# A change to a kernel

A Trainium2 kernel in Tile for eight cores. Each change is traced through the code before it is run; then its result is given, and at the end why.

## The inputs

From the reference program:

~~~python
kernel_name = 'mk_adaln_d1_jaxref_r8_3d26af'
~~~

The reference program's inputs, by name, type and shape, before any split over the cores:

~~~text
L0_attn_x: bfloat16 [32, 256, 128]
L0_attn_wq: bfloat16 [128, 8, 128]
L0_attn_wk: bfloat16 [128, 8, 128]
L0_attn_wv: bfloat16 [128, 8, 128]
L0_attn_wo: bfloat16 [8, 128, 128]
L0_ffn_Wr: bfloat16 [128, 8]
L0_ffn_br: bfloat16 [8]
L0_ffn_W1: bfloat16 [8, 128, 512]
L0_ffn_b1: bfloat16 [8, 512]
L0_ffn_W2: bfloat16 [8, 512, 128]
L0_ffn_b2: bfloat16 [8, 128]
L0_c: bfloat16 [32, 128]
L0_wmod: bfloat16 [128, 768]
~~~

## The kernel

This version passes the check below.

~~~python
import numpy as np
import ml_dtypes
import concourse.bass as bass
from concourse import mybir
BF = mybir.dt.bfloat16
F32 = mybir.dt.float32
ACT = mybir.ActivationFunctionType
ALU = mybir.AluOpType
AX = mybir.AxisListType
NB = 4
H = 8
EPS_LN = 1e-5
EPS_QK = 128 * 1e-6
RM_POOL = 1
def input_shard_spec():
    ax = ("core_a", "core_b", "hbm")
    return {"L0_attn_x": (ax, None, None), "L0_c": (ax, None)}
def P8(h):
    return 512 * (h % 2) + 128 * (h // 2)
def P4(h):
    return 512 * (h % 2) + 256 * (h // 2 % 2)
def _consts():
    pos = np.arange(256, dtype=np.float64)[None, :]
    freq = 1250.0 ** (-np.arange(64, dtype=np.float64) / 64)[:, None]
    rad = pos * freq
    cos = np.tile(np.cos(rad), (2, 1))
    sin = np.tile(np.sin(rad), (2, 1))
    ident = np.eye(128)
    i = np.arange(128)
    neg = np.where(i[None, :] > i[:, None], -1e30, 0.0)
    half = np.zeros((128, 2))
    half[:64, 0] = 1
    half[64:, 1] = 1
    ones = np.ones((128, 128))
    big = np.concatenate([cos, sin, ident, neg, ones, half], axis=1)
    sel = np.zeros((8, 8, 128))
    for h in range(8):
        sel[h, h, :] = 1
    sel16 = np.zeros((16, 8, 128))
    for k in range(8):
        for a in range(2):
            sel16[2 * k + a, k, 64 * a : 64 * a + 64] = 1
    both = np.zeros((16, 2048))
    both[:8, :1024] = sel.reshape(8, 1024)
    both[:, 1024:] = sel16.reshape(16, 1024)
    return big.astype(ml_dtypes.bfloat16), both.astype(ml_dtypes.bfloat16)
def kernel(tc, ins, outs):
    nc = tc.nc
    x_d, c_d = ins["L0_attn_x"], ins["L0_c"]
    out_d = outs[0]
    big_np, sel_np = _consts()
    big_d = nc.inline_tensor(big_np, name="k_big")
    sel_d = nc.inline_tensor(sel_np, name="k_sel")
    CW = big_np.shape[1]
    from contextlib import ExitStack
    with ExitStack() as es:
        cp = es.enter_context(tc.sbuf_pool(name="const", bufs=1))
        wp = es.enter_context(tc.sbuf_pool(name="work", bufs=2))
        pp = es.enter_context(tc.psum_pool(name="ps", bufs=1))
        def ps(tag, name, dt=F32):
            w = 1024 if tag == "big" else 512
            return pp.tile([128, w if dt == F32 else 2 * w], dt, name=name, tag=tag, bufs={"big": 2, "sa": 2, "ssq": 1, "sm": 1}[tag])
        c_sb = cp.tile([4, 128], BF, name="c_sb")
        nc.sync.dma_start(out=c_sb[:], in_=c_d[:, :])
        big = cp.tile([128, CW], BF, name="big")
        nc.scalar.dma_start(out=big[:], in_=big_d[:, :])
        x_sb = cp.tile([128, 8, 128], BF, name="x_sb")
        xs = x_d[:, :, :].rearrange("b (t p) c -> p (b t) c", p=128)
        nc.sync.dma_start(out=x_sb[:, 0:4, :], in_=xs[:, 0:4, :])
        wmod = cp.tile([128, 768], BF, name="wmod")
        nc.sync.dma_start(out=wmod[:], in_=ins["L0_wmod"][:, :])
        wraw = wp.tile([128, 2, 1024], BF, name="wraw", tag="hid", bufs=3)
        nc.sync.dma_start(out=wraw[:, 0, :], in_=ins["L0_attn_wq"][:, :, :].rearrange("m h d -> m (h d)"))
        nc.scalar.dma_start(out=wraw[:, 1, :], in_=ins["L0_attn_wk"][:, :, :].rearrange("m h d -> m (h d)"))
        nc.sync.dma_start(out=x_sb[:, 4:8, :], in_=xs[:, 4:8, :])
        wv = cp.tile([128, 1024], BF, name="wv")
        nc.sync.dma_start(out=wv[:], in_=ins["L0_attn_wv"][:, :, :].rearrange("m h d -> m (h d)"))
        wo = cp.tile([128, 8, 128], BF, name="wo")
        nc.sync.dma_start(out=wo[:], in_=ins["L0_attn_wo"][:, :, :].rearrange("h d m -> d h m"))
        selb = cp.tile([16, 2048], BF, name="selb")
        nc.sync.dma_start(out=selb[:], in_=sel_d[:, :])
        sel = selb[0:8, 0:1024]
        sel16 = selb[:, 1024:2048]
        b1r = cp.tile([32, 128], BF, name="b1r")
        nc.sync.dma_start(out=b1r[:], in_=ins["L0_ffn_b1"][:, :].rearrange("e (t p) -> (e t) p", p=128))
        wr = cp.tile([128, 8], BF, name="wr")
        nc.sync.dma_start(out=wr[:], in_=ins["L0_ffn_Wr"][:, :])
        br = cp.tile([1, 8], BF, name="br")
        nc.sync.dma_start(out=br[:], in_=ins["L0_ffn_br"][None, :])
        b2 = cp.tile([8, 128], BF, name="b2")
        nc.sync.dma_start(out=b2[:], in_=ins["L0_ffn_b2"][:, :])
        w1 = cp.tile([128, 8, 512], BF, name="w1")
        w2 = cp.tile([128, 32, 128], BF, name="w2")
        w1_d = ins["L0_ffn_W1"][:, :, :].rearrange("e c f -> c e f")
        w2_d = ins["L0_ffn_W2"][:, :, :].rearrange("e (t p) c -> p (e t) c", p=128)
        for g in range(2):
            nc.sync.dma_start(out=w1[:, 4 * g : 4 * g + 4, :], in_=w1_d[:, 4 * g : 4 * g + 4, :])
            nc.sync.dma_start(out=w2[:, 16 * g : 16 * g + 16, :], in_=w2_d[:, 16 * g : 16 * g + 16, :])
        cos = big[:, 0:256]
        sin = big[:, 256:512]
        ident = big[:, 512:640]
        neg = big[:, 640:768]
        ones = big[:, 768:896]
        half = big[:, 896:898]
        eps_ln = cp.tile([128, 1], F32, name="eps_ln")
        nc.vector.memset(eps_ln[:], EPS_LN)
        eps_qk = cp.tile([128, 1], F32, name="eps_qk")
        nc.vector.memset(eps_qk[:], EPS_QK)
        NS = mybir.DependencyInfo(mybir.DependencyClass.NoSync, mybir.DependencyReason.DATA)
        phase = {"gate": None, "insts": []}
        def act_t(*args, **kw):
            i = nc.scalar.activation(*args, **kw)
            phase["insts"].append(i.ins)
            if phase["gate"] is not None:
                tc.add_manual_dep(i.ins, phase["gate"].name, NS, reason="table phase")
            return i
        def table_phase(name):
            g = nc.scalar.preload_act_table_set(name)
            for i in phase["insts"]:
                tc.add_manual_dep(g.ins, i.name, NS, reason="table phase")
            if phase["gate"] is not None:
                tc.add_manual_dep(g.ins, phase["gate"].name, NS, reason="table phase")
            phase["gate"], phase["insts"] = g.ins, []
        table_phase("natural_log_exp_and_others")
        th = cp.tile([4, 128], F32, name="th")
        nc.vector.tensor_scalar_max(th[:], c_sb[:], -80.0)
        act_t(th[:], th[:], ACT.Exp, scale=-1.0)
        nc.vector.tensor_scalar_add(th[:], th[:], 1.0)
        nc.vector.reciprocal(th[:], th[:])
        silb = cp.tile([4, 128], BF, name="silb")
        nc.vector.tensor_tensor(silb[:], th[:], c_sb[:], op=ALU.mult)
        psc = ps("sm", "psc", BF)
        nc.tensor.transpose(psc[:, 0:4], silb[:], ident[0:4, 0:4])
        sT = cp.tile([128, 4], BF, name="sT")
        nc.vector.tensor_copy(sT[:], psc[:, 0:4])
        psm = ps("sm", "psm")
        for j in range(6):
            nc.tensor.matmul(psm[:, 4 * j : 4 * j + 4], lhsT=wmod[:, 128 * j : 128 * j + 128], rhs=sT[:], start=True, stop=True)
        modT = cp.tile([128, 6, 4], F32, name="modT")
        nc.vector.tensor_copy(modT[:].rearrange("p a b -> p (a b)"), psm[:, 0:24])
        for j in (1, 4):
            nc.vector.tensor_scalar_add(modT[:, j, :], modT[:, j, :], 1.0)
        wqk = cp.tile([128, 2, 4, 2, 2, 64], BF, name="wqk")
        for s in range(2):
            src = wraw[:, s, :].rearrange("m (p a e f) -> m e p a f", p=4, a=2, e=2)
            for e in range(2):
                nc.gpsimd.tensor_copy(wqk[:, s, :, e, :, :], src[:, e])
        wvo = cp.tile([128, 1024], BF, name="wvo")
        gate = cp.tile([128, 2, 4, 128], F32, name="gate")
        b1T = cp.tile([128, 32], F32, name="b1T")
        def setup2():
            psv = ps("sa", "psv", BF)
            for h in range(8):
                nc.tensor.transpose(psv[:, 128 * h : 128 * h + 128], wv[:, 128 * h : 128 * h + 128], ident)
            wvT = wp.tile([128, 8, 128], BF, name="wvT", tag="ow", bufs=3)
            nc.vector.tensor_copy(wvT[:].rearrange("p h m -> p (h m)"), psv[:])
            yield
            psw = ps("big", "psw")
            for h in range(8):
                nc.tensor.matmul(psw[:, 128 * h : 128 * h + 128], lhsT=wvT[:, h, :], rhs=wo[:, h, :], start=True, stop=True)
            nc.scalar.copy(wvo[:], psw[:])
            yield
            g = cp.tile([128, 2, 4], F32, name="g_c")
            gn = cp.tile([128, 2, 4], F32, name="g_n")
            gm = cp.tile([128, 2, 4], F32, name="g_m")
            src = modT[:, 2:6:3, :]
            nc.vector.tensor_scalar_max(g[:], src, 0.25)
            nc.vector.tensor_scalar_min(gn[:], src, -0.25)
            nc.vector.tensor_scalar(gm[:], src, 0.0, None, op0=ALU.is_ge)
            nc.vector.tensor_tensor(g[:], g[:], gn[:], op=ALU.subtract)
            nc.vector.tensor_tensor(g[:], g[:], gm[:], op=ALU.mult)
            nc.vector.tensor_tensor(g[:], g[:], gn[:], op=ALU.add)
            ghi = cp.tile([128, 2, 4], BF, name="g_hi")
            nc.vector.tensor_copy(ghi[:], g[:])
            glo = cp.tile([128, 2, 4], BF, name="g_lo")
            nc.vector.tensor_tensor(glo[:], g[:], ghi[:], op=ALU.subtract)
            yield
            psg = ps("big", "psg")
            for j in range(2):
                for b in range(4):
                    for n, part in enumerate((ghi, glo)):
                        nc.tensor.matmul(
                            psg[:, j * 512 + b * 128 : j * 512 + b * 128 + 128],
                            lhsT=part[:, j, b : b + 1].to_broadcast([128, 128]),
                            rhs=ident,
                            start=(n == 0),
                            stop=(n == 1),
                        )
            nc.scalar.copy(gate[:].rearrange("p g b c -> p (g b c)"), psg[:])
            yield
            psb = ps("sm", "psb", BF)
            nc.tensor.transpose(psb[:, 0:32], b1r[:], ident[0:32, 0:32])
            nc.vector.tensor_copy(b1T[:], psb[:, 0:32])
            yield
        def norm_stats(src, n, name, newton=False):
            st = wp.tile([128, n, 6], F32, name=name + "_st")
            ag = wp.tile([128, n, 2], F32, name=name + "_ag")
            for t in range(n):
                nc.vector.bn_stats(st[:, t, :], src(t))
                nc.vector.bn_aggr(ag[:, t, :], st[:, t, :])
            ln = wp.tile([128, n], F32, name=name + "_ln")
            rs = wp.tile([128, n], F32, name=name + "_rs")
            if newton:
                rsqrt_dve(rs[:], ag[:, :, 1], n, EPS_LN)
            else:
                act_t(ln[:], ag[:, :, 1], ACT.Ln, bias=eps_ln[:])
                act_t(rs[:], ln[:], ACT.Exp, scale=-0.5)
            return ag, rs
        def norm_T(src, ag, rs, t0, b, jscale, jbias, dst, tag, pt):
            xn = wp.tile([128, 2, 128], BF, name="xn", tag=tag)
            for t in range(2):
                nc.vector.tensor_scalar(xn[:, t, :], src(t), ag[:, t0 + t, 0:1], rs[:, t0 + t : t0 + t + 1], op0=ALU.subtract, op1=ALU.mult)
            pst = ps(pt, "psT", BF)
            for t in range(2):
                nc.tensor.transpose(pst[:, 128 * t : 128 * t + 128], xn[:, t, :], ident)
            nc.vector.tensor_scalar(
                dst, pst[:, 0:256], modT[:, jscale, b : b + 1], modT[:, jbias, b : b + 1], op0=ALU.mult, op1=ALU.add
            )
        def rsqrt_dve(dst, src, n, eps):
            I32 = mybir.dt.int32
            xe = wp.tile([128, n], F32, name="nw_x", tag="nw_x%d" % n)
            nc.vector.tensor_scalar_add(xe[:], src, eps)
            hb = wp.tile([128, n], I32, name="nw_h", tag="nw_h%d" % n)
            nc.vector.tensor_scalar(hb[:], xe[:].bitcast(I32), 1, None, op0=ALU.logical_shift_right)
            y = wp.tile([128, n], F32, name="nw_y", tag="nw_y%d" % n)
            nc.vector.tensor_scalar(y[:].bitcast(I32), hb[:], -1.0, float(0x5F3759DF), op0=ALU.mult, op1=ALU.add)
            t = wp.tile([128, n], F32, name="nw_t", tag="nw_t%d" % n)
            for k in range(2):
                nc.vector.tensor_tensor(t[:], y[:], y[:], op=ALU.mult)
                nc.vector.scalar_tensor_tensor(t[:], xe[:], -0.5, t[:], op0=ALU.mult, op1=ALU.mult)
                nc.vector.scalar_tensor_tensor(dst if k == 1 else y[:], t[:], 1.5, y[:], op0=ALU.add, op1=ALU.mult)
        x1 = cp.tile([128, 8, 128], F32, name="x1")
        h2T = cp.tile([128, 4, 256], BF, name="h2T")
        wgt = cp.tile([128, 8, 8], F32, name="wgt")
        wgtT = cp.tile([8, 8, 128], BF, name="wgtT")
        ag1, rs1 = norm_stats(lambda t: x_sb[:, t, :], 8, "ln1")
        S = [dict() for _ in range(4)]
        def stage_a1(b):
            hT = wp.tile([128, 256], BF, name="hT", bufs=4)
            norm_T(lambda t: x_sb[:, 2 * b + t, :], ag1, rs1, 2 * b, b, 1, 0, hT[:], "xa", "sa")
            yield
            ssq = ps("ssq", "ssq")
            rots, sqs = [], []
            def ssq_mm(p):
                for t in range(2):
                    for s in range(2):
                        col = ((t * 2 + s) * 4 + p) * 2
                        for e in range(2):
                            nc.tensor.matmul(
                                ssq[:, col : col + 2], lhsT=sqs[p][:, s, e, 128 * t : 128 * t + 128], rhs=half, start=(e == 0), stop=(e == 1)
                            )
            for p in range(4):
                raw = wp.tile([128, 2, 2, 256], BF, name="raw", bufs=5)
                sq = wp.tile([128, 2, 2, 256], BF, name="sq", bufs=4)
                for s in range(2):
                    pq = ps("sa", "pq")
                    for e in range(2):
                        nc.tensor.matmul(
                            pq[:, e * 256 : e * 256 + 256], lhsT=wqk[:, s, p, e].rearrange("m a f -> m (a f)"), rhs=hT[:], start=True, stop=True
                        )
                    nc.scalar.copy(raw[:, s].rearrange("p e t -> p (e t)"), pq[:])
                nc.gpsimd.tensor_tensor(sq[:, 0], raw[:, 0], raw[:, 0], op=ALU.mult)
                nc.scalar.activation(sq[:, 1].rearrange("p e t -> p (e t)"), raw[:, 1].rearrange("p e t -> p (e t)"), ACT.Square)
                rv = raw[:].rearrange("p s e t -> p (s e) t")
                cc = wp.tile([128, 4, 256], BF, name="cc")
                ss = wp.tile([128, 4, 256], BF, name="ss")
                nc.vector.tensor_tensor(cc[:], rv, cos.unsqueeze(1).to_broadcast([128, 4, 256]), op=ALU.mult)
                nc.vector.tensor_tensor(ss[:], rv, sin.unsqueeze(1).to_broadcast([128, 4, 256]), op=ALU.mult)
                rot = wp.tile([128, 2, 2, 256], BF, name="rot", bufs=8)
                c4 = cc[:].rearrange("p (s e) t -> p s e t", s=2)
                s4 = ss[:].rearrange("p (s e) t -> p s e t", s=2)
                nc.vector.tensor_tensor(rot[:, :, 0, :], c4[:, :, 0, :], s4[:, :, 1, :], op=ALU.subtract)
                nc.vector.tensor_tensor(rot[:, :, 1, :], c4[:, :, 1, :], s4[:, :, 0, :], op=ALU.add)
                rots.append(rot)
                sqs.append(sq)
                if p > 1:
                    ssq_mm(p - 2)
                yield
            ssq_mm(2)
            ssq_mm(3)
            S[b].update(hT=hT, ssq=ssq, rots=rots)
        def stage_a2(b, newton=False):
            hT, ssq, rots = S[b]["hT"], S[b]["ssq"], S[b]["rots"]
            qk = wp.tile([128, 4, 2, 2, 256], BF, name="qk", bufs=3)
            v = wp.tile([128, 2, 8, 128], BF, name="v", bufs=3)
            S[b].update(qk=qk, v=v)
            r = wp.tile([128, 2, 2, 4, 2], BF, name="r")
            rflat = r[:].rearrange("p t s q a -> p (t s q a)")
            if newton:
                rsqrt_dve(rflat, ssq[:, 0:32], 32, EPS_QK)
            else:
                lnr = wp.tile([128, 32], F32, name="lnr")
                act_t(lnr[:], ssq[:, 0:32], ACT.Ln, bias=eps_qk[:])
                act_t(rflat, lnr[:], ACT.Exp, scale=-0.5)
            def vpart(t):
                for g in range(2):
                    pv = ps("sa", "pv")
                    nc.tensor.matmul(pv[:], lhsT=hT[:, 128 * t : 128 * t + 128], rhs=wvo[:, 512 * g : 512 * g + 512], start=True, stop=True)
                    nc.scalar.copy(v[:, t, 4 * g : 4 * g + 4].rearrange("p h m -> p (h m)"), pv[:])
            vpart(0)
            yield
            prt = ps("sa", "prt", BF)
            for t in range(2):
                nc.tensor.transpose(prt[0:16, 128 * t : 128 * t + 128], r[:, t].rearrange("p s q a -> p (s q a)"), ident)
            rT = wp.tile([16, 256], BF, name="rT")
            nc.vector.tensor_copy(rT[:], prt[0:16, 0:256])
            vpart(1)
            yield
            for p in range(4):
                prb = ps("sa", "prb")
                for s in range(2):
                    k = s * 4 + p
                    nc.tensor.matmul(prb[:, 256 * s : 256 * s + 256], lhsT=sel16[:, 128 * k : 128 * k + 128], rhs=rT[:], start=True, stop=True)
                rb = wp.tile([128, 2, 256], BF, name="rb", bufs=4)
                nc.scalar.copy(rb[:].rearrange("p s t -> p (s t)"), prb[:])
                eng = nc.gpsimd if p < RM_POOL else nc.vector
                eng.tensor_tensor(qk[:, p], rots[p][:], rb[:].unsqueeze(2).to_broadcast([128, 2, 2, 256]), op=ALU.mult)
                yield
        def qs(b, h, e, lo, hi):
            a = 64 * (h % 2)
            return S[b]["qk"][a : a + 64, h // 2, 0, e, lo:hi]
        def ks(b, h, e, lo, hi):
            a = 64 * (h % 2)
            return S[b]["qk"][a : a + 64, h // 2, 1, e, lo:hi]
        def stage_x(b):
            pt0 = wp.tile([128, 8, 256], BF, name="pt0")
            pt1 = wp.tile([128, 8, 128], BF, name="pt1")
            for q in range(2):
                u = ps("big", "w0")
                for e in range(2):
                    for i in range(4):
                        h = 4 * q + i
                        nc.tensor.matmul(u[:, P4(h) : P4(h) + 256], lhsT=ks(b, h, e, 0, 128), rhs=qs(b, h, e, 0, 256), start=(e == 0 and i < 2), stop=(e == 1), skip_group_check=True)
                act_t(pt0[:, 4 * q : 4 * q + 4, :].rearrange("p (k a) j -> p a k j", a=2), u[:].rearrange("p (a k j) -> p a k j", a=2, k=2), ACT.Exp)
                nc.gpsimd.affine_select(
                    out=pt0[:, 4 * q : 4 * q + 4, 0:128], in_=pt0[:, 4 * q : 4 * q + 4, 0:128], compare_op=ALU.is_ge, fill=0.0, base=0, pattern=[[0, 4], [1, 128]], channel_multiplier=-1
                )
                yield
            u = ps("big", "w1")
            for e in range(2):
                for h in range(8):
                    nc.tensor.matmul(u[:, P8(h) : P8(h) + 128], lhsT=ks(b, h, e, 128, 256), rhs=qs(b, h, e, 128, 256), start=(e == 0 and h < 2), stop=(e == 1), skip_group_check=True)
            act_t(pt1[:].rearrange("p (k a) j -> p a k j", a=2), u[:].rearrange("p (a k j) -> p a k j", a=2, k=4), ACT.Exp)
            nc.gpsimd.affine_select(out=pt1[:], in_=pt1[:], compare_op=ALU.is_ge, fill=0.0, base=0, pattern=[[0, 8], [1, 128]], channel_multiplier=-1)
            S[b].update(pt0=pt0, pt1=pt1)
            yield
        def stage_y(b, newton=False):
            v, pt0, pt1 = S[b]["v"], S[b]["pt0"], S[b]["pt1"]
            ows = []
            for t in range(2):
                js = [(pt0[:, :, 128 * t : 128 * t + 128], 0)] + ([(pt1[:], 1)] if t else [])
                pl = ps("sm", "pl")
                po = ps("big", "po")
                for h in range(8):
                    for n, (pt, jt) in enumerate(js):
                        nc.tensor.matmul(pl[:, h : h + 1], lhsT=pt[:, h, :], rhs=ones[:, 0:1], start=(n == 0), stop=(n == len(js) - 1))
                for h in range(8):
                    for n, (pt, jt) in enumerate(js):
                        nc.tensor.matmul(po[:, 128 * h : 128 * h + 128], lhsT=pt[:, h, :], rhs=v[:, jt, h, :], start=(n == 0), stop=(n == len(js) - 1))
                rl = wp.tile([128, 8], F32, name="rl")
                nc.vector.reciprocal(rl[:], pl[:, 0:8])
                ow = wp.tile([128, 8, 128], BF, name="ow", bufs=3)
                nc.vector.tensor_tensor(ow[:], po[:].rearrange("p (h m) -> p h m", h=8), rl[:].unsqueeze(2).to_broadcast([128, 8, 128]), op=ALU.mult)
                ows.append(ow)
                yield
            pa = ps("sm", "pa")
            for t in range(2):
                for h in range(8):
                    nc.tensor.matmul(pa[:, 128 * t : 128 * t + 128], lhsT=ident, rhs=ows[t][:, h, :], start=(h == 0), stop=(h == 7))
            tmp = wp.tile([128, 2, 128], F32, name="atmp")
            nc.vector.tensor_tensor(tmp[:], pa[:, 0:256].rearrange("p (t c) -> p t c", t=2), gate[:, 0, b, :].unsqueeze(1).to_broadcast([128, 2, 128]), op=ALU.mult)
            nc.vector.tensor_tensor(x1[:, 2 * b : 2 * b + 2, :], tmp[:], x_sb[:, 2 * b : 2 * b + 2, :], op=ALU.add)
            yield
            src = lambda t: x1[:, 2 * b + t, :]
            ag, rs = norm_stats(src, 2, "ln2", newton)
            yield
            norm_T(src, ag, rs, 0, b, 4, 3, h2T[:, b, :], "xz", "sm")
            yield
            plg = ps("sm", "plg")
            for t in range(2):
                nc.tensor.matmul(plg[:, 8 * t : 8 * t + 8], lhsT=h2T[:, b, 128 * t : 128 * t + 128], rhs=wr[:], start=True, stop=False)
                nc.tensor.matmul(plg[:, 8 * t : 8 * t + 8], lhsT=ones[0:1, :], rhs=br[:], start=False, stop=True)
            lg = wp.tile([128, 2, 8], F32, name="lg", bufs=4)
            nc.vector.tensor_copy(lg[:].rearrange("p t e -> p (t e)"), plg[:, 0:16])
            S[b].update(lg=lg)
            yield
        def stage_z(b):
            lg = S[b]["lg"]
            top = wp.tile([128, 2, 8], F32, name="top")
            for t in range(2):
                nc.vector.max(top[:, t, :], lg[:, t, :])
            bc = lambda a: a.to_broadcast([128, 2, 8])
            fl = lambda a: a[:].rearrange("p t e -> p (t e)")
            ex = wp.tile([128, 2, 8], F32, name="ex")
            nc.vector.tensor_tensor(ex[:], lg[:], bc(top[:, :, 0:1]), op=ALU.subtract)
            act_t(fl(ex), fl(ex), ACT.Exp)
            mk = wp.tile([128, 2, 8], F32, name="mk")
            nc.vector.tensor_tensor(mk[:], lg[:], bc(top[:, :, 1:2]), op=ALU.is_ge)
            yield
            sm = wp.tile([128, 2, 1], F32, name="sm")
            nc.vector.tensor_reduce(sm[:].rearrange("p t o -> p (t o)"), ex[:], axis=AX.X, op=ALU.add)
            nc.vector.reciprocal(sm[:], sm[:])
            ex2 = wp.tile([128, 2, 8], F32, name="ex2")
            nc.vector.scalar_tensor_tensor(ex2[:], ex[:], -1.0, bc(sm[:]), op0=ALU.add, op1=ALU.mult)
            act_t(fl(ex2), fl(ex2), ACT.Exp)
            yield
            nc.vector.tensor_tensor(ex2[:], ex2[:], mk[:], op=ALU.mult)
            sm2 = wp.tile([128, 2, 1], F32, name="sm2")
            nc.vector.tensor_reduce(sm2[:].rearrange("p t o -> p (t o)"), ex2[:], axis=AX.X, op=ALU.add)
            nc.vector.reciprocal(sm2[:], sm2[:])
            wslc = wgt[:, 2 * b : 2 * b + 2, :]
            nc.vector.tensor_tensor(wslc, ex2[:], bc(sm2[:]), op=ALU.mult)
            wb = wp.tile([128, 2, 8], BF, name="wb")
            nc.vector.tensor_copy(wb[:], wslc)
            yield
            pw = ps("sm", "pw", BF)
            for t in range(2):
                nc.tensor.transpose(pw[0:8, 128 * t : 128 * t + 128], wb[:, t, :], ident)
            nc.vector.tensor_copy(wgtT[:, 2 * b : 2 * b + 2, :].rearrange("p t k -> p (t k)"), pw[0:8, 0:256])
            yield
        def ffn(g):
            b0 = 2 * g
            pf = ps("ssq", "pf")
            rhs = h2T[:, b0 : b0 + 2, :].rearrange("p b t -> p (b t)")
            for k in range(4):
                nc.tensor.matmul(pf[:, 128 * k : 128 * k + 128], lhsT=wgtT[:, 4 * g + k, :], rhs=b2[:], start=(k == 0), stop=False, skip_group_check=True)
            prev = None
            for e in range(9):
                if e < 8:
                    hid = wp.tile([128, 4, 512], BF, name="hid", bufs=3)
                    for f2 in range(2):
                        ph = ps("big", "ph")
                        for i in range(2):
                            f = 2 * f2 + i
                            nc.tensor.matmul(ph[:, 512 * i : 512 * i + 512], lhsT=w1[:, e, 128 * f : 128 * f + 128], rhs=rhs, start=True, stop=True)
                            act_t(hid[:, f, :], ph[:, 512 * i : 512 * i + 512], ACT.Gelu, bias=b1T[:, 4 * e + f : 4 * e + f + 1])
                        if f2 == 0:
                            yield
                if prev is not None:
                    pe, ph_ = prev
                    py = ps("sa", "py")
                    for t in range(4):
                        for f in range(4):
                            nc.tensor.matmul(py[:, 128 * t : 128 * t + 128], lhsT=ph_[:, f, 128 * t : 128 * t + 128], rhs=w2[:, 4 * pe + f, :], start=(f == 0), stop=(f == 3))
                    yw = wp.tile([128, 4, 128], BF, name="yw", bufs=3)
                    nc.vector.tensor_tensor(
                        yw[:],
                        py[:].rearrange("p (t c) -> p t c", t=4),
                        wgt[:, 4 * g : 4 * g + 4, pe : pe + 1].to_broadcast([128, 4, 128]),
                        op=ALU.mult,
                    )
                    for k in range(4):
                        nc.tensor.matmul(pf[:, 128 * k : 128 * k + 128], lhsT=ident, rhs=yw[:, k, :], start=False, stop=(pe == 7), skip_group_check=True)
                prev = (e, hid)
                yield
            for b in range(2):
                ob = wp.tile([128, 2, 128], BF, name="ob")
                tmp = wp.tile([128, 2, 128], F32, name="ftmp")
                nc.vector.tensor_tensor(tmp[:], pf[:, 256 * b : 256 * b + 256].rearrange("p (t c) -> p t c", t=2), gate[:, 1, b0 + b, :].unsqueeze(1).to_broadcast([128, 2, 128]), op=ALU.mult)
                nc.vector.tensor_tensor(ob[:], tmp[:], x1[:, 2 * b0 + 2 * b : 2 * b0 + 2 * b + 2, :], op=ALU.add)
                send(b0 + b, ob)
                yield
        every = cp.tile([128, 4, 8, 256], BF, name="every")
        def send(b, ob):
            dst = every[:, b]
            with tc.collective(replica_groups=[list(range(8))], shared_outs=[dst], sems=1) as cc:
                (recv,) = cc.sems
                inc = cc.remote_dma_broadcast_einops(dst, ob[:].rearrange("p t c -> p (t c)"), remote_sem=recv, repeat="R p f -> S p R f")
                cc.wait_inc(recv, inc, acquire=[dst])
            od = out_d[:, :, :].rearrange("(r b) (t p) c -> b t p r c", r=8, p=128)
            for t in range(2):
                nc.sync.dma_start(out=od[b, t], in_=every[:, b, :, 128 * t : 128 * t + 128])
        def merge(*gens):
            st = [[g, n, 0] for g, n in gens]
            while st:
                st.sort(key=lambda r: r[2] / r[1])
                try:
                    next(st[0][0])
                    st[0][2] += 1
                except StopIteration:
                    st.pop(0)
                else:
                    continue
        def chain(*gens):
            for g in gens:
                yield from g
        def inter(*gens):
            st = [[g, n, 0] for g, n in gens]
            while st:
                st.sort(key=lambda r: r[2] / r[1])
                try:
                    next(st[0][0])
                except StopIteration:
                    st.pop(0)
                    continue
                st[0][2] += 1
                yield
        def full(b):
            return chain(stage_x(b), stage_y(b), stage_z(b))
        merge((stage_a1(0), 5), (setup2(), 5))
        merge((stage_a2(0), 6), (stage_a1(1), 5))
        merge((full(0), 14), (inter((stage_a2(1), 6), (stage_a1(2), 5)), 11))
        merge((full(1), 14), (inter((stage_a2(2), 6), (stage_a1(3), 5)), 11))
        merge((full(2), 14), (stage_a2(3), 6))
        merge((stage_x(3), 3))
        table_phase("gelu_and_others")
        merge((ffn(0), 20), (stage_y(3, newton=True), 6))
        table_phase("natural_log_exp_and_others")
        merge((stage_z(3), 4))
        table_phase("gelu_and_others")
        merge((ffn(1), 20))
~~~

## The check

Each version is built for the chip and then run in the instruction-level simulator with its race detector on. The run must end, and the outputs must be finite and agree with the reference within bounds. A version can fail by a data race, a semaphore race, a deadlock, NaN or inf, wrong values, a read of memory that it has not written, or a refusal by the build. The simulator fills memory that was never written with NaN and refuses most reads of bytes that still belong to an earlier tile. Tile gives a tile its slot at its first write; tiles of one tag take their slots in the order in which the code first writes them, while other ready work may be reordered; a deadlock over slots is found when the kernel is built. The race detector takes semaphore waits and drains, with what follows from them, as order. Queue order serves between TensorE's matmuls and transposes, except in the row-tile case below; on another engine it does not order a compute instruction's write after an earlier compute instruction's read, whatever the distance. It also counts as data races, when nothing orders them, two engines on one PSUM bank and 32-partition quadrant, reads included; two matmuls from different row tiles of one tiling mode into one bank and quadrant; and two Pool instructions in which different Q7 cores both read or both write the same 16 partitions, the cores being counted from each operand's start partition. A wait on an engine's compute instruction covers its earlier compute instructions. Most reads of SBUF or PSUM bytes last written under another tensor's name are refused, padding included.

## Change 1, to the kernel above

~~~diff
--- before.py
+++ after.py
@@ -420,11 +420,18 @@
             yield
         def ffn(g):
             b0 = 2 * g
-            pf = ps("ssq", "pf")
             rhs = h2T[:, b0 : b0 + 2, :].rearrange("p b t -> p (b t)")
-            for k in range(4):
-                nc.tensor.matmul(pf[:, 128 * k : 128 * k + 128], lhsT=wgtT[:, 4 * g + k, :], rhs=b2[:], start=(k == 0), stop=False, skip_group_check=True)
-            prev = None
+            late = g == 0
+            def start():
+                pf = ps("sa" if late else "ssq", "pf")
+                for k in range(4):
+                    nc.tensor.matmul(pf[:, 128 * k : 128 * k + 128], lhsT=wgtT[:, 4 * g + k, :], rhs=b2[:], start=(k == 0), stop=False, skip_group_check=True)
+                return pf
+            def add(e, yw):
+                for k in range(4):
+                    nc.tensor.matmul(pf[:, 128 * k : 128 * k + 128], lhsT=ident, rhs=yw[:, k, :], start=False, stop=(e == 7), skip_group_check=True)
+            pf = None if late else start()
+            prev, yws = None, []
             for e in range(9):
                 if e < 8:
                     hid = wp.tile([128, 4, 512], BF, name="hid", bufs=3)
@@ -442,17 +449,22 @@
                     for t in range(4):
                         for f in range(4):
                             nc.tensor.matmul(py[:, 128 * t : 128 * t + 128], lhsT=ph_[:, f, 128 * t : 128 * t + 128], rhs=w2[:, 4 * pe + f, :], start=(f == 0), stop=(f == 3))
-                    yw = wp.tile([128, 4, 128], BF, name="yw", bufs=3)
+                    yw = wp.tile([128, 4, 128], BF, name="yw", bufs=9)
                     nc.vector.tensor_tensor(
                         yw[:],
                         py[:].rearrange("p (t c) -> p t c", t=4),
                         wgt[:, 4 * g : 4 * g + 4, pe : pe + 1].to_broadcast([128, 4, 128]),
                         op=ALU.mult,
                     )
-                    for k in range(4):
-                        nc.tensor.matmul(pf[:, 128 * k : 128 * k + 128], lhsT=ident, rhs=yw[:, k, :], start=False, stop=(pe == 7), skip_group_check=True)
+                    yws.append(yw)
+                    if not late:
+                        add(pe, yw)
                 prev = (e, hid)
                 yield
+            if late:
+                pf = start()
+                for e in range(8):
+                    add(e, yws[e])
             for b in range(2):
                 ob = wp.tile([128, 2, 128], BF, name="ob")
                 tmp = wp.tile([128, 2, 128], F32, name="ftmp")
@@ -481,6 +493,10 @@
                     st.pop(0)
                 else:
                     continue
+        def take(g, n):
+            for _ in range(n):
+                next(g)
+                yield
         def chain(*gens):
             for g in gens:
                 yield from g
@@ -500,11 +516,15 @@
         merge((stage_a1(0), 5), (setup2(), 5))
         merge((stage_a2(0), 6), (stage_a1(1), 5))
         merge((full(0), 14), (inter((stage_a2(1), 6), (stage_a1(2), 5)), 11))
-        merge((full(1), 14), (inter((stage_a2(2), 6), (stage_a1(3), 5)), 11))
-        merge((full(2), 14), (stage_a2(3), 6))
-        merge((stage_x(3), 3))
+        merge((full(1), 14), (stage_a2(2), 6))
+        merge((stage_x(2), 3))
         table_phase("gelu_and_others")
-        merge((ffn(0), 20), (stage_y(3, newton=True), 6))
+        f0 = ffn(0)
+        merge((take(f0, 9), 9), (chain(stage_a1(3), stage_a2(3, newton=True)), 11), (stage_y(2, newton=True), 6))
+        table_phase("natural_log_exp_and_others")
+        merge((stage_x(3), 3), (stage_z(2), 4))
+        table_phase("gelu_and_others")
+        merge((f0, 11), (stage_y(3, newton=True), 6))
         table_phase("natural_log_exp_and_others")
         merge((stage_z(3), 4))
         table_phase("gelu_and_others")
~~~

### Trace

**1. The diff, hunk by hunk.**
- `ffn`, head: for g = 0 (`late`) `pf` moves from tag "ssq" to tag "sa" and its opening matmuls move to the end. g = 1 still opens `pf` in "ssq" at once.
- `ffn`, body: `yw` goes from 3 to 9 buffers. All `yw` go into `yws`, and the adds into `pf` are immediate only for g = 1.
- `ffn`, tail: for g = 0, `start()` and then eight `add` calls.
- `take`: a generator that draws n steps from another.
- Driver: `stage_a1(3)`, `stage_a2(3, newton=True)` and `stage_y(2, newton=True)` run beside the first nine steps of `ffn(0)`. `stage_x(3)` runs with `stage_z(2)`, then the rest of `f0` with `stage_y(3)`. There are two more table phases, and new tags `nw_x32`, `nw_h32`, `nw_y32`, `nw_t32`.

**2. Does `take(f0, 9)` stop at a sane place?** For e = 0..7 `ffn` yields twice, for e = 8 once, and in the tail twice: 16 + 1 + 2 = 19. Nine draws cover e = 0..3 (8 yields) and the first yield of e = 4. So `next(g)` cannot end inside `take`, and 10 yields remain for `merge((f0, 11), ...)`. At the pause, `hid` of e = 4 is half written (f = 0, 1), `prev` is (3, hid3), and `yws` holds e = 0, 1, 2. The live `hid` tiles are 3 and 4, two of three slots. On resumption e = 4 finishes, py of e = 3 reads hid3, and e = 5 takes the third slot. No other stage uses tag "hid" by then (`wraw` was read at the start).

**3. Python scoping.** `start()` has its own local `pf` and returns it. `add` reads the `pf` of `ffn`, set by `pf = None if late else start()` and again by `pf = start()` before the late adds. With g = 1 it is set before the loop. With g = 0, `if not late` keeps `add` from meeting `None`. The names bind properly.

**4. Slots of `yw`.** ffn(0) writes eight tiles, all held until the tail; 8 ≤ 9. ffn(1) first takes the ninth, then slots released by the tail's matmuls, which come earlier in the code. With three slots the fourth would have waited on a tail add behind it; nine remove that cycle.

**5. Slots of "sa" (two banks).** Could the long-lived `pf` trap a later tile? Its first write comes after the e = 8 trip, where py of e = 7 has been read into `yw`. After that the only merged stream is `stage_y(3)`, which uses "sm" (`pl`, `pa`, psT through `norm_T(..., "xz", "sm")`, `plg`) and "big" (`po`). No "sa" tile is needed between `pf`'s write and its last read, the b = 1 `tensor_tensor`. During the first nine steps "sa" serves py, psT, pq, pv, prt and prb; each is written and read out within one generator step, so no tile waits on one written later. ffn(1)'s py can use the other slot meanwhile.

**6. Slot of "ssq" (one bank).** ssq(2) is read in `stage_a2(2)` during the full(1) merge. ssq(3) is first written in `stage_a1(3)` at p = 2 and read by `rsqrt_dve` in `stage_a2(3)`. ffn(1)'s `pf` comes after. Had ffn(0) kept "ssq", its `pf` would have held the bank beside ssq(3); the move avoids that.

**7. Accumulation in the new bank.** The old contents of the "sa" bank are py data, with bits set only in its last column group. `start=(k == 0)` clears the bank's bits across all four quadrants; the Trainium skill's PSUM page says such a matmul clears the whole 2 KiB bank, and that later ones without the flag overwrite where the bit is clear. So k = 1, 2, 3 overwrite and the eight adds accumulate. No other `start=True` matmul goes to this bank while `pf` lives. The sum has the same terms in the same order as before.

**8. Data for the early f0.** `rhs` is h2T batches 0 and 1; `wgt[:, 0:4, pe]` and wgtT 0..3 come from z(0) and z(1). All are written by full(0) and full(1), which precede it. y(2) writes h2T[:, 2] and z(2) writes wgt[:, 4:6], disjoint parts.

**9. Order of the moved stages.** `chain` starts a2(3) only after a1(3) has run `S[b].update(hT=..., ssq=..., rots=...)`. y(2) needs v(2) (a2(2), earlier) and pt0/pt1(2) (`merge((stage_x(2), 3))`, earlier). z(2) needs lg(2) from y(2). x(3) needs qk(3), complete after the chain. Rotations: qk(3) and v(3), three buffers each, take the slots of batch 0, whose readers x(0) and y(0) are past. pt0(3) takes the slot of pt0(1), read in y(1). rot, eight buffers, holds two batches, enough.

**10. The new Newton call with n = 32.** It reads one PSUM operand, `ssq[:, 0:32]`, all of whose columns `ssq_mm` writes: col = ((2t+s)·4+p)·2 plus 2 reaches 0..31. `dst` is `rflat`, bf16 in SBUF, which the `Exp` also wrote. Shapes are [128, 32] throughout. The shift runs on int32, and the constant step is in fp32, rounding the seed's low bits. Two Newton steps from an error of about 3.4 % give roughly 0.17 %, then 5e-6, far below bf16 rounding. The formula rsqrt(ssq + EPS_QK) equals the old Ln/Exp pair.

**11. Activation tables and gates.** Does the Gelu phase contain a function of another set? a1(3) issues `ACT.Square` and copies outside `act_t`; newton a2 and y use neither Ln nor Exp. The skill's ScalarE page says a missing function gives garbage, but also that a compiler pass puts a load before each activation needing one, so at worst time is lost. Gates point backward: the natural-log gate waits on Gelus of e = 0..3 and half of e = 4, none of which needs x(3) or z(2). The next Gelu gate waits on those exps, which need only earlier work and the slots of step 5. No cycle forms.

**12. PSUM conflicts.** x(3) uses row tiles 0 and 64; `P4` and `P8` send odd heads to a separate bank. z(2)'s `pw` is a full-height transpose in "sm", another bank. Pool operands all start at partition 0, so cores keep to their partitions. Sends stay in order 0, 1, 2, 3.

**13. Space.** `yw` adds 6 × 1024 = 6144 bytes and the n = 32 tags 4 × 2 × 128 = 1024. The const tiles sum to about 67,136 bytes, the work tiles to about 137,800: near 204,900. Against about 208 KiB (212,992) some 8 KB stay free. PSUM remains 4 + 2 + 1 + 1 = 8 banks.

**14. Weighing.** No fault was followed to a failure. The riskiest new access is the late `pf` in a shared "sa" bank, closed by `pf = start()` standing after the last py and by `start=(k == 0)`. Small doubts remain over Square beside the preloaded Gelu set and over SBUF room. The forecast is that the version will pass.

Verdict before the run: it passes the check (chance of passing: 86 in 100).

### Result

The version passed the check.

## Why change 1 passed

A near version deadlocked:

~~~text
concourse.bass_interp.DeadlockException: Deadlock detected!
Tile ssq_1173 (needed by I-1280, InstMatmult from kernel.py::249) is waiting for a slot of tag 'ssq' (without tag= or offset=, a tile's tag is its name) of pool 'ps' (bufs=1); all of that tag's slots are held by pf_1132.
Tile hid_1533 (needed by I-1536, InstActivation from kernel.py::112) is waiting for a slot of tag 'hid' (without tag= or offset=, a tile's tag is its name) of pool 'work' (bufs=3); all of that tag's slots are held by hid_1255, hid_1363, hid_1473.
If the tiles on a line above must be live at the same time, raise bufs= for their tag or give some of them another tag.
[cut]
~~~

From that version to this one:

~~~diff
--- before.py
+++ after.py
@@ -421,9 +421,16 @@
         def ffn(g):
             b0 = 2 * g
-            pf = ps("ssq", "pf")
             rhs = h2T[:, b0 : b0 + 2, :].rearrange("p b t -> p (b t)")
-            for k in range(4):
-                nc.tensor.matmul(pf[:, 128 * k : 128 * k + 128], lhsT=wgtT[:, 4 * g + k, :], rhs=b2[:], start=(k == 0), stop=False, skip_group_check=True)
-            prev = None
+            late = g == 0
+            def start():
+                pf = ps("sa" if late else "ssq", "pf")
+                for k in range(4):
+                    nc.tensor.matmul(pf[:, 128 * k : 128 * k + 128], lhsT=wgtT[:, 4 * g + k, :], rhs=b2[:], start=(k == 0), stop=False, skip_group_check=True)
+                return pf
+            def add(e, yw):
+                for k in range(4):
+                    nc.tensor.matmul(pf[:, 128 * k : 128 * k + 128], lhsT=ident, rhs=yw[:, k, :], start=False, stop=(e == 7), skip_group_check=True)
+            pf = None if late else start()
+            prev, yws = None, []
             for e in range(9):
                 if e < 8:
@@ -443,5 +450,5 @@
                         for f in range(4):
                             nc.tensor.matmul(py[:, 128 * t : 128 * t + 128], lhsT=ph_[:, f, 128 * t : 128 * t + 128], rhs=w2[:, 4 * pe + f, :], start=(f == 0), stop=(f == 3))
-                    yw = wp.tile([128, 4, 128], BF, name="yw", bufs=3)
+                    yw = wp.tile([128, 4, 128], BF, name="yw", bufs=9)
                     nc.vector.tensor_tensor(
                         yw[:],
@@ -450,8 +457,13 @@
                         op=ALU.mult,
                     )
-                    for k in range(4):
-                        nc.tensor.matmul(pf[:, 128 * k : 128 * k + 128], lhsT=ident, rhs=yw[:, k, :], start=False, stop=(pe == 7), skip_group_check=True)
+                    yws.append(yw)
+                    if not late:
+                        add(pe, yw)
                 prev = (e, hid)
                 yield
+            if late:
+                pf = start()
+                for e in range(8):
+                    add(e, yws[e])
             for b in range(2):
                 ob = wp.tile([128, 2, 128], BF, name="ob")
~~~

The easiest place to break is the single "ssq" slot, because `stage_a1(3)` now runs inside the first nine steps of `ffn(0)`. In the near version `pf = ps("ssq", "pf")` opened at the head of `ffn`, and its last reader is in the tail, after all eight experts. The later Gelus wait for the exps of `stage_x(3)`, which need `qk` of batch 3, hence `ssq` of batch 3, hence the slot that `pf` holds. The message prints this: ssq_1173, needed by I-1280, waits for the slot held by pf_1132. Its second line, hid_1533 behind three held `hid` tiles, is likely a consequence: the `py` that reads the oldest of them is first written after `prt` of the same tag "sa", and `prt` needs `r`, which reads the blocked `ssq`.

The passing version has `ps("sa" if late else "ssq", "pf")` and calls `pf = start()` only after the loop. By then every `py` of `ffn(0)` has been written and read, and `stage_y(3)` takes only "sm" and "big", so the late `pf` traps nobody in "sa". The eight `yw` tiles held until then fit in `bufs=9`. `start=(k == 0)` clears the reused bank's written bits, a rule from the Trainium skill's PSUM page. The slot rule comes from the message.

The trace in hindsight. The forecast was right. Step 6 decided it: "its `pf` would have held the bank beside ssq(3)" is the near version's printed fault. Steps 4 and 5 close the two risks that the move creates, the held `yw` tiles and the shared "sa" slots. One clause of step 11 is false, without harm: the exps of `stage_x(3)` do not need only "the slots of step 5", since they read `u` tiles of tag "big", which step 5 treats only for `stage_y(3)`. Those tiles, like `ph` and `po`, are written and read out within one generator step, so the conclusion that no cycle forms stands. The recount agrees: 19 yields, nine drawn, ten left; eight `yw` in nine slots; 67,136 bytes of constants and 137,792 of work tiles with 32-byte padding, 204,928 in all, leaving about 7,900 of about 212,800. The result settles for the build and the simulator the two doubts left open, SBUF room and `ACT.Square` in the Gelu phase; the chip was not run.

To carry over. When a stage is moved inside the lifetime of a long-lived PSUM accumulator, check whether it needs that accumulator's tag and whether the accumulator's last read depends on the stage. If the accumulator is opened late instead, count the operands held for it against their `bufs` and list who else uses its new tag until its last read.
